# A change to a kernel

A Trainium2 kernel in raw Bass. Each change is traced through the code before it is run; then its result is given, and at the end why.

## The inputs

From the reference program:

~~~python
kernel_name = 'mk_conv_attn_hybrid_d2_conv_nhwc128_r4_824e5c'
~~~

The reference program's inputs, by name, type and shape:

~~~text
x: float32 [16, 16, 16, 32]
L0_conv_w_qkv: float32 [32, 384]
L0_conv_w_out: float32 [128, 32]
L0_conv_b_out: float32 [32]
L0_conv_g_ln: float32 [32]
L0_conv_b_ln: float32 [32]
L1_attn_Wq: float32 [32, 32]
L1_attn_Wk: float32 [32, 32]
L1_attn_Wv: float32 [32, 32]
L1_ffn_W: float32 [32, 32]
L1_ffn_V: float32 [32, 32]
L1_ffn_gamma: float32 [32]
L1_ffn_beta: float32 [32]
~~~

## The kernel

This version passes the check below. Parts that the changes do not touch are left out, as marked.

~~~python
from contextlib import ExitStack
import numpy as np
import concourse.bass as bass
from concourse import mybir
ALU = mybir.AluOpType
ACT = mybir.ActivationFunctionType
F32 = mybir.dt.float32
BF16 = mybir.dt.bfloat16
I32 = mybir.dt.int32
AX_X = mybir.AxisListType.X
P = 128
def conv_attn_rnn(nc, x, w_qkv, w_out, b_out, g_ln, b_ln, w_q, w_k, w_v, w_ffn, v_ffn, gamma, beta, out):
# ... lines 13 to 26 left out
    STRIDE = 4
    CHUNKS = T // STRIDE
    WARM = 11
# ... lines 30 to 32 left out
    RPC = R // CHAINS
# ... lines 34 to 36 left out
    with ExitStack() as ctx:
        def sb(name, shape, dt=F32):
            return ctx.enter_context(nc.sbuf_tensor(name, shape, dt))
# ... lines 40 to 42 left out
        bank = [pair[i // 2][:, i % 2] for i in range(4)]
# ... lines 44 to 46 left out
        bank += [opair[:, 0], opair[:, 1]]
        x_tok = sb("x_tok", [P, HALVES, R, G, C])
        wqk4 = sb("wqk4", [P, 2 * P])
        wqk4_b = sb("wqk4_b", [P, 2 * P], BF16)
        wout_sb = sb("wout_sb", [P, C])
        wout_sum = sb("wout_sum", [P, 1])
        wout_c = sb("wout_c", [P, C])
        wout_bd = sb("wout_bd", [P, HEADS, C])
        wv_t = sb("wv_t", [P, 2, 2, C])
        proj = sb("proj", [P, HEADS, 4 * C + 2])
        brow = sb("brow", [P, C])
        bsum = sb("bsum", [P, 1])
        gln_bc = sb("gln_bc", [P, C])
        bln_bc = sb("bln_bc", [P, C])
        w_raw = sb("w_raw", [C, 3 * P + 5 * C + 2])
        small4 = sb("small4", [P, 5 * C + 2])
        gam4 = small4[:, 5 * C:5 * C + 1]
        bet4 = small4[:, 5 * C + 1:5 * C + 2]
        small_bd = sb("small_bd", [P, 5, G, C])
        w3_bd = sb("w3_bd", [P, 3 * P])
# ... lines 67 to 73 stand in the diff
        rep_id = sb("rep_id", [C, G, C])
        negid_b = sb("negid_b", [P, P], BF16)
        mask_sum = sb("mask_sum", [P, P + 1])
        blockmask = mask_sum[:, 0:P].rearrange("p (h c) -> p h c", h=HEADS)
        groupavg = sb("groupavg", [P, G, C])
        ones_f = sb("ones_f", [P, 1])
        halfneg = sb("halfneg", [P, 8])
        rows32 = sb("rows32", [P, C], BF16)
        sel_q = sb("sel_q", [P, HALVES, HEADS, C], BF16)
        sel_k = sb("sel_k", [P, P], BF16)
        sel_s = sb("sel_s", [P, HALVES, P], BF16)
        mask_ts = sb("mask_ts", [P, P], BF16)
        mask_st = sb("mask_st", [P, P], BF16)
        gn_stats = sb("gn_stats", [P, R, 6])
        gn_mv = sb("gn_mv", [P, R, 2])
        gn_log = sb("gn_log", [P, R])
        gn_rs = sb("gn_rs", [P, R])
        xnT = sb("xnT", [P, R, TW])
        xnT_b = sb("xnT_b", [P, R, TW], BF16)
        xn1 = sb("xn1", [P, R, HALVES, G, 2 * C])
# ... lines 94 to 165 left out
        s_xn1 = sem("s_xn1")
# ... lines 167 to 232 left out
        s_full = sem("s_full")
# ... lines 234 to 247 left out
        def place(s):
            at = (s - WARM) // STRIDE
            return (s - WARM) % STRIDE, at, max(0, -at)
# ... lines 251 to 276 left out
        def _(sp):
# ... lines 278 to 293 left out
            for n, w in enumerate((gamma, beta)):
                at = 3 * P + 5 * C + n
                sp.dma_start(w_raw[:, at:at + 1], w.rearrange("(c a) -> c a", a=1)).then_inc(s_wsmall, 16)
            def residual_out(r):
# ... lines 298 to 301 left out
                for h in range(HALVES):
                    at = (r % RPC) * CHUNKS + h * (CHUNKS // 2)
                    sp.dma_start(resid[at:at + CHUNKS // 2, r // RPC].rearrange("j m g c -> j m (g c)"),
# ... lines 305 to 316 left out
        def _(pool):
# ... lines 318 to 334 left out
            def gn_cast(r):
                pool.wait_ge(s_xnT, r + 1)
                pool.tensor_copy(xnT_b[:, r], xnT[:, r]).then_inc(s_xnTb, 1)
            def tnT_cast(r):
                pool.wait_ge(s_tnT, r + 1)
                pool.tensor_copy(tnT_b[:, r], tnT[:, r]).then_inc(s_tnTb, 1)
            def residual_bias(r):
                pool.wait_ge(s_lnp, 32)
                pool.wait_ge(s_x[r], 16 * HALVES)
                pool.tensor_tensor(xb[:, r].rearrange("p (h g) c -> p h g c", h=HALVES), x_tok[:, :, r],
                                   bln_bc[:, None, None, :].broadcast_to([P, HALVES, G, C]), ALU.add).then_inc(s_xb, 1)
            def permutation():
                link(pool.memset(perm[:], 0.0))
                select(perm[:], ALU.not_equal, 1.0, 0, [[-1, STRIDE], [-STRIDE, P // STRIDE]]).then_inc(s_perm, 1)
            def triangles():
                link(pool.memset(mask_ts[:], 0.0))
                link(select(mask_ts[:], ALU.is_ge, MASKED, 0, [[-1, P]]))
                link(pool.memset(mask_st[:], 0.0))
                select(mask_st[:], ALU.is_ge, MASKED, 0, [[1, P]], -1).then_inc(s_tri, 1)
            def values_pad():
                pool.memset(v1[:, :, :, :, C + 1:], 0.0)
                pool.memset(v1[:, :, :, :, C:C + 1], 1.0).then_inc(s_pad, 1)
            def averages():
                link(pool.memset(groupavg[:], 0.0))
                for g in range(G - 1):
                    link(select(groupavg[:], ALU.not_equal, 1.0 / G, -C * g, [[0, G], [-1, C]]))
                select(groupavg[:], ALU.not_equal, 1.0 / G, -C * (G - 1), [[0, G], [-1, C]]).then_inc(s_const, 1)
            def heads(r):
                pool.wait_ge(s_z4, 2 * (r + 1))
                w = heads_of(r)
                link(pool.tensor_tensor(w[:, :, 0], w[:, :, 0], w[:, :, 1], ALU.add))
                w = w[:, :, 0].rearrange("p i (h a n) -> p i h a n", h=HALVES, a=2)
                pool.tensor_tensor(z[:, r].rearrange("p (h i a) c -> p i h a c", h=HALVES, i=2),
                                   w[:, :, :, :, 0:C], w[:, :, :, :, C:2 * C], ALU.add).then_inc(s_z, 1)
            def scale_heads(r):
                pool.wait_ge(s_lnp, 32)
                pool.wait_ge(s_z, r + 1)
                link(pool.tensor_tensor(zg[:, r], z[:, r], gln_bc[:, None, :].broadcast_to([P, 8, C]), ALU.mult))
            def bc(t):
                return t[:, :, None].broadcast_to([P, G * HALVES, C])
            def residual_in(r):
                pool.wait_ge(s_xb, r + 1)
                pool.wait_ge(s_rs[0], r + 1)
                link(pool.tensor_tensor(zg[:, r], zg[:, r], bc(ln_rs[:, 0, r]), ALU.mult))
                pool.tensor_tensor(t1[:, r], zg[:, r], xb[:, r], ALU.add).then_inc(s_t1, 1)
            def add_attention(r):
                pool.wait_ge(s_attn, r + 1)
                pool.tensor_tensor(t2[:, r], attn[:, r], t1[:, r], ALU.add).then_inc(s_t2, 1)
            def center_2(r):
                pool.wait_ge(s_mean, r + 1)
                pool.tensor_tensor(tc[:, 1, r], t2[:, r], bc(ln_mean[:, 2, r]), ALU.subtract).then_inc(s_sqin[2], 1)
            def normalize_2(r):
                pool.wait_ge(s_ve[2], r + 1)
                link(pool.tensor_tensor(ln_rs[:, 2, r], ln_ve[:, 2, r], halfneg[:], ALU.pow))
# ... lines 389 to 427 stand in the diff
            pool.memset(state[:, :, 0:STRIDE - 1], 0.0).then_inc(s_kept, 1)
            for c in range(CHAINS):
                rr = slice(c * RPC, (c + 1) * RPC)
                pool.wait_ge(s_y[c], STEPS)
                pool.tensor_tensor(diff[:, rr], warm[:, WARM - 1, rr, 1:CHUNKS], ys[:, STRIDE - 1, rr, 0:CHUNKS - 1],
                                   ALU.subtract).then_inc(s_diff, 1)
            with step_by_step(pool):
                with pool.Fori(0, CHUNKS) as j:
                    pool.wait_ge(s_state, (j + 1) * STRIDE + 1)
                    pool.tensor_copy(ys[:, :, :, bass.ds(j, 1)],
                                     state[:].rearrange("p r m -> p m r")[:, :, :, None]).then_inc(s_kept, 1)
        @block.scalar
        def _(act):
            def evac(dst, src, ready, n, done):
                act.wait_ge(ready, n)
                act.copy(dst, src).then_inc(done, 1)
            act.preload_act_table_set("natural_log_exp_and_others")
            def wqk_cast():
                evac(wqk4_b[:], bank[0][:, 0:2 * P], s_rep, 1, s_wqkb)
            def wqk_out():
                evac(wqk4[:], bank[0][:, 0:2 * P], s_rep, 1, s_wqk4)
            def sel_out_qk():
                act.wait_ge(s_rows32, 1)
                n = HALVES * HEADS
                act.copy(sel_q[:].rearrange("p h e c -> p (h e) c"), rows32[:, 0:n, None].broadcast_to([P, n, C]))
                act.copy(sel_k[:], rows32[:, n:n + 1].broadcast_to([P, P])).then_inc(s_sel, 1)
            def sel_out_s():
                act.wait_ge(s_rows32, 1)
                act.copy(sel_s[:], rows32[:, 0:HALVES, None].broadcast_to([P, HALVES, P])).then_inc(s_sel, 1)
            def gn_cast(r):
                act.wait_ge(s_xnT, r + 1)
                act.copy(xnT_b[:, r], xnT[:, r]).then_inc(s_xnTb, 1)
            def gn(r):
                act.wait_ge(s_gnve, r + 1)
                act.activation(gn_log[:, r:r + 1], gn_mv[:, r, 1:2], ACT.Ln, bias=eps_c[:, 0:1]).then_inc(s_gnlog, 1)
                act.wait_ge(s_gnlog, r + 1)
                act.activation(gn_rs[:, r:r + 1], gn_log[:, r:r + 1], ACT.Exp, scale=-0.5).then_inc(s_gnrs, 1)
            def weights_out():
                act.wait_ge(s_wpe, 3)
                act.activation(score_bd[:], bank[7][:, 0:P], ACT.Copy, scale=ATTN_SCALE)
                act.copy(w3_bd[:], bank[7][:, P:4 * P]).then_inc(s_wts, 1)
            def xn1_out(r):
                evac(xn1[:, r, :, :, 0:C], xbank[r][:, 0:256].rearrange("p (h g c) -> p h g c", h=2, g=G),
                     s_xnk, r + 1, s_xn1)
            def exp_a(r, g):
                act.wait_ge(s_qk, r * G + g + 1)
                act.activation(eqk[:, r, g], bank[g][:], ACT.Exp).then_inc(s_expA, 1)
# ... lines 475 to 480 left out
            def square_z(r):
                act.wait_ge(s_z, r + 1)
                act.activation(sq[:, 0, r], z[:, r], ACT.Square).then_inc(s_sq[0], 1)
            def gram_out(r):
                evac(gram[:, r].rearrange("p b n -> p (b n)"), gbank[r][:, 0:2 * P], s_gram, r + 1, s_gramS)
            def tnT_out(r):
                evac(tnT[:, r], tbank[r][:, 0:TW], s_T, r + 1, s_tnT)
            def uTb_out(r):
                evac(uT_b[:, r], bank[4][:, 0:TW], s_u, r + 1, s_uTb)
            def uT_out(r):
                evac(uT[:, r], bank[4][:, 0:TW], s_u, r + 1, s_uT)
            def v1_out(r):
                evac(v1[:, r, :, :, 0:C], bank[4][:, 256:512].rearrange("p (h g c) -> p h g c", h=2, g=G),
                     s_u, r + 1, s_v1)
            def values_out(r):
                evac(pvT[:, r], vbank[r][:].rearrange("p (b t) -> p b t", b=2), s_pv, 2 * (r + 1), s_pvT)
            def exp_b(r, g):
                act.wait_ge(s_st, r * G + g + 1)
                if g == 0:
                    act.wait_ge(s_out, 2 * (r + 1))
                act.activation(probsT[:, r, g], bank[g][:, 0:3 * P], ACT.Exp).then_inc(s_expB, 1)
            def tn2T_out(r):
                evac(tn2T[:, r], wbank[r][:, 0:TW], s_T2, r + 1, s_tn2T)
            def ffn_out(r):
                evac(wxT[:, r], wbank[r][:, 0:TW], s_wx, r + 1, s_wxS)
            logs = [0]
            def rstd(n, r):
                act.wait_ge(s_ve[n], r + 1)
                act.activation(ln_log[:, n, r], ln_sum[:, n, r], ACT.Ln, bias=eps_c[:, 0:1], scale=1.0 / C).then_inc(s_log, 1)
                logs[0] += 1
                act.wait_ge(s_log, logs[0])
                act.activation(ln_rs[:, n, r], ln_log[:, n, r], ACT.Exp, scale=-0.5).then_inc(
                    s_rs_l if n == 2 else s_rs[n], 1)
            def sigmoid_table():
                act.activation(table_in[:], halfneg[:, 0:1], ACT.Sigmoid)
            def all_out():
                evac(w_all[:], bank[1][:, 0:P], s_wall, 1, s_wallS)
            def square_1(r):
                square(1, tc[:, 0], r)
            def square_2(r):
# ... lines 521 to 628 stand in the diff
                for c in range(CHAINS):
                    rr = slice(c * RPC, (c + 1) * RPC)
                    dst = warm[:, s, rr, j0:CHUNKS] if s < WARM else ys[:, s - WARM, rr, :]
                    if s == 0:
                        if c == 0:
                            act.wait_ge(s_rows, 2)
                        act.wait_ge(s_bnsc, 1)
                        act.wait_ge(s_wxS, R)
                        act.activation(warm[:, 0, rr, j0:j0 + CHUNKS].rearrange("p r (h j) -> p r h j", h=HALVES),
                                       wxT[:, rr].rearrange("p r (h m j) -> p m r h j", h=HALVES, m=STRIDE)[:, m],
                                       ACT.Sigmoid, bias=bn_sc[:, 7:8], scale=bn_sc[:, 4:5]).then_inc(s_y[c], 1)
                        continue
                    else:
                        act.wait_ge(s_pre[c], s)
                        src = part(c, s)
                    act.activation(dst, src, ACT.Sigmoid).then_inc(s_y[c], 1)
            store(act, slice(G // 2, G), slice(2, STRIDE), 5)
            with step_by_step(act):
                with act.Fori(0, CHUNKS) as j:
# ... lines 648 to 652 left out
        def _(dve):
# ... lines 654 to 658 left out
            dve.memset(idle_b[:], 1.0).then_inc(s_idle, 1)
# ... lines 660 to 672 left out
            def gn_stats_of(r):
                dve.wait_ge(s_xT, r + 1)
                link(dve.bn_stats(gn_stats[:, r], xbank[r][:, 0:TW]))
                dve.bn_aggr(gn_mv[:, r], gn_stats[:, r]).then_inc(s_gnve, 1)
            def gn_apply(r):
                dve.wait_ge(s_gnrs, r + 1)
                dve.tensor_scalar(xnT[:, r], xbank[r][:, 0:TW], gn_mv[:, r, 0:1], gn_rs[:, r:r + 1],
                                  ALU.subtract, ALU.mult).then_inc(s_xnT, 1)
            def weights_1():
# ... lines 682 to 686 left out
                dve.tensor_tensor(wout_bd[:], wout_c[:, None, :].broadcast_to([P, HEADS, C]), blockmask[:],
                                  ALU.mult).then_inc(s_wprep, 1)
            def bias_rows():
                dve.wait_ge(s_const, 1)
                dve.wait_ge(s_wout, 32)
                for b in range(2):
                    dve.tensor_tensor(ctxo[:, b, :, 2 * C:2 * C + 2],
                                      blockmask[:, 0:2, 0:1].rearrange("p h o -> p o h").broadcast_to([P, G, 2]),
                                      blockmask[:, 2:4, 0:1].rearrange("p h o -> p o h").broadcast_to([P, G, 2]), ALU.add)
                link(dve.tensor_reduce(bsum[:], brow[:], AX_X, ALU.add))
                link(dve.tensor_scalar(bsum[:], bsum[:], 1.0 / C, None, ALU.mult))
                for a in range(2):
                    at = 2 * C * a + C
                    dve.tensor_scalar(proj[at:at + 1, 0, 2 * C * a:2 * C * a + C], brow[at:at + 1, :], bsum[at:at + 1, 0:1],
                                      None, ALU.subtract)
                    ins = dve.memset(proj[at:at + 1, :, 4 * C + a:4 * C + a + 1], 1.0)
                ins.then_inc(s_brow, 1)
            def weights_2():
                dve.wait_ge(s_wpe, 1)
                dve.tensor_copy(wv_t[:, :, 0, :], bank[7][:, None, 0:C].broadcast_to([P, 2, C])).then_inc(s_wev, 1)
            def weights_3():
                dve.wait_ge(s_wpe, 2)
                for a in range(2):
                    for f in range(2):
                        at = 2 * C * a + C * f
                        ins = dve.tensor_copy(proj[2 * C * a:2 * C * a + C, f::2, at:at + C],
                                              bank[7][2 * C * a:2 * C * a + C, 0:P].rearrange("p (e c) -> p e c", e=HEADS)[:, f::2])
                ins.then_inc(s_wev, 1)
            def weights_4():
                dve.wait_ge(s_small4, 1)
                dve.tensor_tensor(small_bd[:], small4[:, 0:5 * C].rearrange("p (n c) -> p n c", n=5)[:, :, None, :]
                                  .broadcast_to([P, 5, G, C]), blockmask[:, None].broadcast_to([P, 5, G, C]),
                                  ALU.mult).then_inc(s_wprep, 1)
            def recurrence_start():
                dve.wait_ge(s_small4, 1)
                link(dve.tensor_reduce(vsum[:, 0:1], small4[:, 4 * C:5 * C], AX_X, ALU.add))
                dve.scalar_tensor_tensor(out=vsum[:, 1:2], in0=vsum[:, 0:1], scalar=FIRST, in1=bet4,
                                         op0=ALU.mult, op1=ALU.add)
                dve.memset(warm[:, :, :, 0:LEAD], 0.0).then_inc(s_rows, 1)
            def max_a(r, i):
                dve.wait_ge(s_maxA, r * G + 2 * i + 2)
                dve.tensor_reduce(max_b16[:, r, 2 * i:2 * i + 2, 0:HALVES * HEADS],
                                  pair[i][:, :, 0:256].rearrange("p g (n d) -> p g n d", d=C), AX_X, ALU.max)
                dve.tensor_reduce(max_b16[:, r, 2 * i:2 * i + 2, HALVES * HEADS], pair[i][:, :, 256:512],
                                  AX_X, ALU.max).then_inc(s_redA, 1)
            def shift_a(r):
                dve.wait_ge(s_negA, r + 1)
                dve.tensor_copy(ashift[:, r], neg_bank(r)[:, 384:]).then_inc(s_shA, 1)
            def contexts(r):
# ... lines 736 to 741 left out
                dve.tensor_tensor(ctxo[:, r % 2, :, 0:2 * C].rearrange("p (b a) n -> p b a n", b=2),
                                  m[:, :, 0:4 * C].rearrange("p b (a n) -> p b a n", a=2),
                                  rk[:, :, :, None].broadcast_to([P, 2, 2, 2 * C]), ALU.mult).then_inc(s_ctxS, 1)
            def heads(r, i):
# ... lines 746 to 749 left out
                dve.tensor_tensor(heads_of(r)[:, i].rearrange("p f (k s c) -> p f k s c", k=4, s=2),
                                  o[:, :, :, 0:2 * C].rearrange("p f k (s c) -> p f k s c", s=2),
                                  rq[:, :, :, :, None].broadcast_to([P, 2, 4, 2, C]), ALU.mult).then_inc(s_z4, 1)
            def bc(t):
                return t[:, :, None].broadcast_to([P, G * HALVES, C])
            def variance(n, r):
# ... lines 756 to 768 left out
            def normalize(n, r):
# ... lines 770 to 778 left out
            def gain(r):
                dve.wait_ge(s_t1, r + 1)
                center(1, t1, r, s_sqin[1])
            def max_b(r, i):
                dve.wait_ge(s_maxB, r * G + 2 * i + 2)
                dve.tensor_reduce(smax_b[:, r, 2 * i:2 * i + 2, 0], pair[i][:, :, 0:P], AX_X, ALU.max)
                dve.tensor_reduce(smax_b[:, r, 2 * i:2 * i + 2, 1], pair[i][:, :, P:3 * P],
                                  AX_X, ALU.max).then_inc(s_redB, 1)
            def shift_b(r):
                dve.wait_ge(s_negB, r + 1)
                dve.tensor_copy(sshift[:, r], bank[5 if r else 7][:, 0:P]).then_inc(s_shB, 1)
            def attend(r):
                dve.wait_ge(s_pvk, r + 1)
                pv = vbank[r][:].rearrange("p (k n) -> p k n", n=2 * C)
                link(dve.reciprocal(psum_r[:, r], pv[:, :, C]))
                dve.tensor_tensor(attn[:, r], pv[:, :, 0:C], bc(psum_r[:, r]), ALU.mult).then_inc(s_attn, 1)
            def add_attention(r):
                dve.wait_ge(s_attn, r + 1)
                link(dve.tensor_tensor(t2[:, r], attn[:, r], t1[:, r], ALU.add))
            def gain_2(r):
                center(2, t2, r, s_sqin_l)
            def mean_2(r):
                dve.wait_ge(s_t2, r + 1)
                mean(2, t2, r).then_inc(s_mean, 1)
            def moments_out():
# ... lines 804 to 890 stand in the diff
            dve.scalar_tensor_tensor(out=products[:], in0=bank[7][:, 0:P].rearrange("p (g c) -> p g c", g=G), scalar=1.0,
                                     in1=small4[:, 3 * C:4 * C][:, None, :].broadcast_to([P, G, C]),
                                     op0=ALU.mult, op1=ALU.mult, accum_out=bn_sc[:, 1:2])
            link(dve.tensor_scalar(bn_sc[:, 3:4], bank[7][:, P:P + 1], bn_sc[:, 2:3], ROWS * EPS, ALU.mult, ALU.add))
            dve.tensor_tensor(bn_sc[:, 0:1], bn_sc[:, 1:2], bn_sc[:, 3:4], ALU.add).then_inc(s_bnve, 1)
            dve.wait_ge(s_bnrs, 1)
            link(dve.scalar_tensor_tensor(out=bn_sc[:, 4:5], in0=bn_sc[:, 5:6], scalar=ROWS ** 0.5, in1=gam4,
                                          op0=ALU.mult, op1=ALU.mult))
            dve.scalar_tensor_tensor(out=bn_sc[:, 7:8], in0=bn_sc[:, 4:5], scalar=bn_sc[:, 2:3], in1=vsum[:, 1:2],
                                     op0=ALU.mult, op1=ALU.add).then_inc(s_bnsc, 1)
            dve.scalar_tensor_tensor(out=bn_sc[:, 6:7], in0=bn_sc[:, 4:5], scalar=bn_sc[:, 2:3], in1=bet4,
                                     op0=ALU.mult, op1=ALU.add).then_inc(s_bnsc, 1)
            dve.wait_ge(s_bnsc, 2)
            dve.wait_ge(s_wxS, R)
            def seed(s):
                if s >= 4:
                    for c in range(CHAINS):
                        dve.wait_ge(s_y[c], s - 2)
                dve.tensor_scalar(parts[s][:, :, 0:RPC * CHUNKS].rearrange("p c (r h j) -> p c r h j", r=RPC, h=HALVES),
                                  wxT[:].rearrange("p (c r) (h m j) -> p m c r h j", c=CHAINS, h=HALVES, m=STRIDE)
                                  [:, place(s)[0]], bn_sc[:, 4:5], bn_sc[:, 6:7], ALU.mult, ALU.add).then_inc(s_seed, 1)
            dve.wait_ge(s_full, 1)
# ... lines 913 to 926 left out
            residual(3, slice(0, 1), 4).then_inc(s_fin, 1)
            residual(3, slice(1, 2), 5).then_inc(s_fin, 1)
            dve.wait_ge(s_diff, CHAINS)
            link(dve.tensor_reduce(worst[:, 0:1], diff[:].rearrange("p r j -> p (r j)"), AX_X, ALU.max,
                                   apply_absolute_value=True))
            dve.tensor_scalar(worst[:, 1:2], worst[:, 0:1], AGREE, None, ALU.is_gt).then_inc(s_worst, 1)
            dve.wait_ge(s_votes, 1)
            dve.tensor_copy(again[:], vote_bank[0:1, 0:1]).then_inc(s_flag, 1)
            with step_by_step(dve):
                for m in range(STRIDE):
                    ins = dve.tensor_scalar(wxn[:, m].rearrange("p r (h j) -> p r h j", h=HALVES),
                                            wxT[:].rearrange("p r (h m j) -> p m r h j", h=HALVES, m=STRIDE)[:, m],
                                            bn_sc[:, 4:5], bn_sc[:, 6:7], ALU.mult, ALU.add)
                ins.then_inc(s_wxn, 1)
                dve.wait_ge(s_stored, 16 * STORES)
                for m in range(STRIDE):
                    residual(m, both, 5 + m + 1).then_inc(s_fin, 1)
        @block.tensor
        def _(pe):
# ... lines 946 to 952 stand in the diff
                if r == 0:
                    pe.wait_ge(s_ident, 2)
                if r == 3:
                    pe.wait_ge(s_xn1, 2)
                for h in range(HALVES):
                    ins = pe.transpose(xbank[r][:, h * P:(h + 1) * P], x_tok[:, h, r].rearrange("p g c -> p (g c)"),
                                       ident[:])
                ins.then_inc(s_xT, 1)
            def x_back(r):
                pe.wait_ge(s_xnT, r + 1)
                for h in range(HALVES):
                    ins = pe.transpose(xbank[r][:, h * P:(h + 1) * P], xnT[:, r, h * P:(h + 1) * P], ident[:])
                ins.then_inc(s_xnk, 1)
            def qk_weights():
                pe.wait_ge(s_wraw, 16)
                pe.matmul(bank[0][:, 0:2 * P], rep, w_raw[:, 0:2 * P], start=True, stop=True).then_inc(s_rep, 1)
            def value_weights():
                pe.wait_ge(s_wraw, 16)
                pe.wait_ge(s_ident, 2)
                pe.transpose(bank[7][:, 0:C], w_raw[:, 2 * P:3 * P], ident[0:C, 0:C]).then_inc(s_wpe, 1)
# ... lines 973 to 978 left out
            def small_rows():
                pe.wait_ge(s_wsmall, 16 * 7)
                pe.wait_ge(s_wev, 2)
                pe.matmul(bank[7][:, 0:5 * C + 2], rep, w_raw[:, 3 * P:], start=True, stop=True).then_inc(s_rep, 1)
            def small_blocks():
# ... lines 984 to 989 left out
            def max_a(r, i):
# ... lines 991 to 1004 left out
            def neg_a(r):
                if r == 0:
                    pe.wait_ge(s_wev, 1)
                if r == 1:
                    pe.wait_ge(s_xn1, R)
# ... lines 1010 to 1016 left out
            def queries(r, i):
                pe.wait_ge(s_redA, 2 * r + i + 1)
                for g in (2 * i, 2 * i + 1):
                    pe.matmul(bank[g][:, 0:256], rows(wqk4, g)[:, 0:P], rows(xnT, g)[:, r, :],
                              start=True, stop=True)
            def keys(r, i):
                for h in range(HALVES):
                    for g in (2 * i, 2 * i + 1):
                        pe.matmul(bank[g][:, 256 + h * P:256 + (h + 1) * P], rows(xnT, g)[:, r, h * P:(h + 1) * P],
                                  rows(wqk4, g)[:, P:2 * P], start=False, stop=True, skip_group_check=True)
            def shifts_a(r, i):
# ... lines 1028 to 1035 left out
                for g in gs:
                    pe.matmul(bank[g][:, 256:512].rearrange("p (h n) -> p h n", h=HALVES), rows(sel_k, g)[:],
                              rows(ashift, g)[:, r, None, :].broadcast_to([C, HALVES, P]),
                              start=False, stop=True, skip_group_check=True).then_inc(s_qk, 1)
            def grams(r, b):
                if r == 0:
                    pe.wait_ge(s_xn1, 1)
                else:
                    pe.wait_ge(s_xn1, r + 1)
# ... lines 1045 to 1055 left out
            def contexts(r):
# ... lines 1057 to 1066 left out
            def outs(r, i):
                pe.wait_ge(s_ctxS, r + 1)
                if r == 0 and i == 0:
                    pe.wait_ge(s_wts, 1)
                    pe.wait_ge(s_xn1, 3)
# ... lines 1072 to 1076 left out
                for a in range(2):
                    for h in range(HALVES):
                        for f in range(2):
                            at = slice(2 * C * f, 2 * C * (f + 1))
                            ins = pe.matmul(opair[:, f, n * (2 * h + a):n * (2 * h + a + 1)],
                                            eqk[at, r, 2 * i + a, h * P:(h + 1) * P], ctxo[at, r % 2, 2 * i + a, :],
                                            start=True, stop=True)
                ins.then_inc(s_out, 1)
            def turn(r):
# ... lines 1086 to 1098 left out
            def project(r):
# ... lines 1100 to 1107 left out
            def max_b(r, i):
# ... lines 1109 to 1127 left out
            def neg_b(r):
# ... lines 1129 to 1138 left out
            def scores(r, i):
# ... lines 1140 to 1147 left out
            def masks(r, i):
                for g in (2 * i, 2 * i + 1):
                    for ks in range(HALVES):
                        pe.matmul(bank[g][:, 256 * ks:256 * ks + P], ident_b[:], mask_st[:],
                                  start=False, stop=True, skip_group_check=True)
            def shifts_b(r, i):
# ... lines 1154 to 1157 left out
                for ks in range(HALVES):
                    for qs in range(ks, HALVES):
                        at = 256 * ks + (qs - ks) * P
                        for g in gs:
                            ins = pe.matmul(bank[g][:, at:at + P], rows(sel_s, g)[:, qs], rows(sshift, g)[:, r],
# ... lines 1163 to 1165 left out
            def values(r, b):
# ... lines 1167 to 1188 left out
            def turn_2(r):
# ... lines 1190 to 1215 left out
                if r == 0:
                    pe.wait_ge(s_expB, R * G)
                for h in range(HALVES):
                    ins = pe.matmul(bank[0][:, 0:P + 1], tn2[:, r, h, 0:P], tn2[:, r, h, :],
                                    start=(r == 0 and h == 0), stop=(r == R - 1 and h == HALVES - 1))
                if r == R - 1:
                    ins.then_inc(s_gram2, 1)
            def ffn_moments():
                pe.wait_ge(s_moments, 1)
                pe.wait_ge(s_wallS, 1)
                pe.matmul(bank[7][:, 0:P + 1], w_all[:], moments[:], start=True, stop=True).then_inc(s_bnp, 1)
            def ffn(r):
                pe.wait_ge(s_tn2T, r + 1)
                pe.matmul(wbank[r][:, 0:TW], wT_bd, tn2T[:, r], start=True, stop=True).then_inc(s_wx, 1)
            pe.wait_ge(s_idle, 1)
            awake(7)
            awake(7)
            awake(7)
            awake(7)
            awake(7)
# ... lines 1236 to 1390 stand in the diff
                j0 = place(s)[2]
                for c in range(CHAINS):
                    rr = slice(c * RPC, (c + 1) * RPC)
                    src = warm[:, s - 1, rr, j0:CHUNKS] if s <= WARM else ys[:, s - 1 - WARM, rr, :]
                    pe.wait_ge(s_y[c], s)
                    if c == 0:
                        pe.wait_ge(s_seed, s)
                    pe.matmul(part(c, s), vT_bd, src, start=False, stop=True,
                              skip_group_check=True).then_inc(s_pre[c], 1)
                if s > WARM:
                    if s == STEPS - 1:
                        pe.wait_ge(s_fin, 1)
                    for c in range(CHAINS):
                        ins = back(s - WARM - 1, c)
                    ins.then_inc(s_yT, 1)
            for c in range(CHAINS):
                pe.wait_ge(s_y[c], STEPS)
                back(STRIDE - 1, c).then_inc(s_yT, 1)
            pe.wait_ge(s_worst, 1)
            pe.matmul(vote_bank[0:1, 0:1], worst[:, 1:2], ones_f[:], start=True, stop=True).then_inc(s_votes, 1)
# ... lines 1411 to 1442 left out
~~~

## The check

Each version is built for the chip and then run in the instruction-level simulator with its race detector on. The run must end, and the outputs must be finite and agree with the reference within bounds. A version can fail by a data race, a semaphore race, a deadlock, NaN or inf, wrong values, a read of memory that it has not written, or a refusal by the build. The simulator fills memory that was never written with NaN and refuses most reads of bytes that still belong to an earlier tile.

## Change 1, to the kernel above

~~~diff
--- before.py
+++ after.py
@@ -67,7 +67,7 @@
         wvT_bd, wT_bd, vT_bd = (w3_bd[:, n * P:(n + 1) * P] for n in range(3))
         score_bd = sb("score_bd", [P, P])
         table_in = sb("table_in", [P, 1])
-        idle_b = sb("idle_b", [P, 512], BF16)
+        idle_b = sb("idle_b", [P, P], BF16)
         ident = sb("ident", [P, P])
         ident_b = sb("ident_b", [P, P], BF16)
         perm = sb("perm", [P, STRIDE, P // STRIDE])
@@ -389,39 +389,39 @@
                 pool.tensor_tensor(tn2[:, r, :, 0:P].rearrange("p h (g c) -> p h g c", g=G),
                                    tc[:, 1, r].rearrange("p (h g) c -> p h g c", g=G),
                                    bc(ln_rs[:, 2, r]).rearrange("p (h g) c -> p h g c", g=G), ALU.mult).then_inc(s_tn[1], 1)
+            gn_cast(1)
             block_diagonal()
-            averages()
+            gn_cast(2)
+            gn_cast(3)
             residual_bias(0)
             residual_bias(1)
-            gn_cast(1)
-            gn_cast(2)
+            residual_bias(2)
+            residual_bias(3)
+            permutation()
+            triangles()
+            values_pad()
+            averages()
             heads(0)
-            gn_cast(3)
-            triangles()
             scale_heads(0)
             residual_in(0)
             heads(1)
             scale_heads(1)
             residual_in(1)
             tnT_cast(0)
-            values_pad()
             heads(2)
-            residual_bias(2)
             scale_heads(2)
             residual_in(2)
             tnT_cast(1)
-            residual_bias(3)
-            permutation()
             heads(3)
             scale_heads(3)
             residual_in(3)
             tnT_cast(2)
+            tnT_cast(3)
             add_attention(0)
             center_2(0)
-            tnT_cast(3)
+            normalize_2(0)
             add_attention(1)
             center_2(1)
-            normalize_2(0)
             normalize_2(1)
             pool.wait_ge(s_bnve, 1)
             pool.tensor_tensor(bn_sc[:, 5:6], bn_sc[:, 0:1], halfneg[:, 0:1], ALU.pow).then_inc(s_bnrs, 1)
@@ -521,108 +521,108 @@
                 square(2, tc[:, 1], r)
             def small4_out():
                 evac(small4[:], bank[7][:, 0:5 * C + 2], s_rep, 2, s_small4)
-            sel_out_qk()
             gn(0)
             wqk_cast()
-            sel_out_s()
             gn_cast(0)
             wqk_out()
             gn(1)
+            sel_out_qk()
+            sel_out_s()
+            gn(2)
             xn1_out(0)
             xn1_out(1)
-            gn(2)
             gn(3)
+            xn1_out(2)
             exp_a(0, 0)
             exp_a(0, 1)
-            xn1_out(2)
             exp_a(0, 2)
             exp_a(0, 3)
+            xn1_out(3)
             small4_out()
+            weights_out()
             gram_out(0)
-            xn1_out(3)
-            weights_out()
             exp_a(1, 0)
             exp_a(1, 1)
             exp_a(1, 2)
             exp_a(1, 3)
             gram_out(1)
-            square_z(0)
             exp_a(2, 0)
             exp_a(2, 1)
             exp_a(2, 2)
+            exp_a(2, 3)
+            square_z(0)
+            gram_out(2)
             rstd(0, 0)
-            exp_a(2, 3)
-            gram_out(2)
+            exp_a(3, 0)
             square_1(0)
-            square_z(1)
-            rstd(1, 0)
-            rstd(0, 1)
-            exp_a(3, 0)
-            tnT_out(0)
             exp_a(3, 1)
             exp_a(3, 2)
+            rstd(1, 0)
             exp_a(3, 3)
+            square_z(1)
+            tnT_out(0)
+            gram_out(3)
+            rstd(0, 1)
             uTb_out(0)
-            square_1(1)
-            gram_out(3)
             uT_out(0)
             v1_out(0)
+            exp_b(0, 0)
+            exp_b(0, 1)
+            square_1(1)
+            exp_b(0, 2)
+            exp_b(0, 3)
             square_z(2)
             rstd(1, 1)
+            tnT_out(1)
             rstd(0, 2)
-            tnT_out(1)
-            exp_b(0, 0)
-            exp_b(0, 1)
-            exp_b(0, 2)
+            uTb_out(1)
+            uT_out(1)
+            v1_out(1)
             square_1(2)
-            uTb_out(1)
-            exp_b(0, 3)
-            uT_out(1)
+            square_z(3)
             rstd(1, 2)
-            v1_out(1)
-            square_z(3)
-            rstd(0, 3)
             tnT_out(2)
-            values_out(0)
             exp_b(1, 0)
             exp_b(1, 1)
             uTb_out(2)
             exp_b(1, 2)
             exp_b(1, 3)
+            uT_out(2)
+            v1_out(2)
+            rstd(0, 3)
+            values_out(0)
             square_1(3)
-            uT_out(2)
             rstd(1, 3)
-            v1_out(2)
             tnT_out(3)
             exp_b(2, 0)
             exp_b(2, 1)
             uTb_out(3)
             exp_b(2, 2)
             exp_b(2, 3)
+            uT_out(3)
+            v1_out(3)
             values_out(1)
-            uT_out(3)
             square_2(0)
+            tn2T_out(0)
             exp_b(3, 0)
             exp_b(3, 1)
-            v1_out(3)
             exp_b(3, 2)
+            exp_b(3, 3)
+            ffn_out(0)
+            values_out(2)
             square_2(1)
-            values_out(2)
-            exp_b(3, 3)
             values_out(3)
             square_2(2)
-            tn2T_out(0)
-            ffn_out(0)
             tn2T_out(1)
+            rstd(2, 2)
+            ffn_out(1)
             square_2(3)
-            rstd(2, 2)
             rstd(2, 3)
             all_out()
             sigmoid_table()
-            ffn_out(1)
             tn2T_out(2)
+            ffn_out(2)
             tn2T_out(3)
-            ffn_out(2)
             ffn_out(3)
             for s in range(STEPS):
                 m, at, j0 = place(s)
@@ -804,87 +804,80 @@
                 dve.wait_ge(s_gram2, 1)
                 dve.tensor_tensor(moments[:], bank[0][:, 0:P + 1], mask_sum[:], ALU.mult).then_inc(s_moments, 1)
             gn_stats_of(0)
-            weights_2()
             gn_apply(0)
             gn_stats_of(1)
             gn_apply(1)
+            gn_stats_of(2)
             max_a(0, 0)
             max_a(0, 1)
-            gn_stats_of(2)
+            weights_2()
+            gn_apply(2)
+            shift_a(0)
             gn_stats_of(3)
-            shift_a(0)
-            gn_apply(2)
             weights_1()
+            bias_rows()
             gn_apply(3)
-            bias_rows()
             weights_3()
             max_a(1, 0)
+            max_a(1, 1)
             weights_4()
-            max_a(1, 1)
+            shift_a(1)
+            recurrence_start()
             contexts(0)
-            shift_a(1)
             heads(0, 0)
             max_a(2, 0)
+            max_a(2, 1)
+            shift_a(2)
             heads(0, 1)
-            max_a(2, 1)
             contexts(1)
-            shift_a(2)
-            variance(0, 0)
             heads(1, 0)
             max_a(3, 0)
+            max_a(3, 1)
+            shift_a(3)
             heads(1, 1)
-            max_a(3, 1)
+            variance(0, 0)
+            contexts(2)
             gain(0)
-            contexts(2)
             variance(1, 0)
+            heads(2, 0)
+            normalize(1, 0)
+            heads(2, 1)
             variance(0, 1)
-            shift_a(3)
-            normalize(1, 0)
-            heads(2, 0)
-            gain(1)
-            heads(2, 1)
-            variance(1, 1)
             max_b(0, 0)
             max_b(0, 1)
+            shift_b(0)
+            gain(1)
             contexts(3)
-            shift_b(0)
+            heads(3, 0)
+            variance(1, 1)
+            normalize(1, 1)
+            heads(3, 1)
             variance(0, 2)
-            normalize(1, 1)
-            heads(3, 0)
+            max_b(1, 0)
             gain(2)
-            heads(3, 1)
+            max_b(1, 1)
+            shift_b(1)
             variance(1, 2)
-            max_b(1, 0)
-            max_b(1, 1)
+            normalize(1, 2)
             variance(0, 3)
-            normalize(1, 2)
-            shift_b(1)
+            max_b(2, 0)
             gain(3)
+            max_b(2, 1)
+            shift_b(2)
             attend(0)
-            max_b(2, 0)
-            max_b(2, 1)
             variance(1, 3)
+            normalize(1, 3)
             mean_2(0)
-            normalize(1, 3)
-            shift_b(2)
             max_b(3, 0)
             max_b(3, 1)
+            shift_b(3)
             attend(1)
-            shift_b(3)
+            variance(2, 0)
             mean_2(1)
-            variance(2, 0)
-            recurrence_start()
-            variance(2, 1)
             attend(2)
             add_attention(2)
             gain_2(2)
-            attend(3)
-            add_attention(3)
-            gain_2(3)
-            variance(2, 2)
-            variance(2, 3)
-            normalize(2, 2)
-            normalize(2, 3)
+            variance(2, 1)
             moments_out()
             dve.wait_ge(s_bnp, 1)
             link(dve.tensor_scalar(bn_sc[:, 2:3], bank[7][:, P:P + 1], -1.0 / ROWS, None, ALU.mult))
@@ -946,7 +939,7 @@
             def rows(t, g):
                 return t[C * g:C * (g + 1)]
             def awake(at):
-                pe.matmul(bank[at][:], idle_b[:, 0:P], idle_b[:], start=True, stop=True)
+                pe.matmul(bank[at][:], idle_b[:], idle_b[:, 0:1].broadcast_to([P, 512]), start=True, stop=True)
             rep = rep_id[:].rearrange("p g c -> p (g c)")
             def x_in(r):
                 pe.wait_ge(s_x[r], 16 * HALVES)
@@ -1236,155 +1229,162 @@
             awake(7)
             x_in(0)
             qk_weights()
-            value_weights()
             x_in(1)
+            awake(7)
+            x_in(2)
+            awake(7)
+            awake(7)
             x_back(0)
             max_a(0, 0)
             max_a(0, 1)
-            x_in(2)
             x_back(1)
             awake(7)
             awake(7)
+            value_weights()
+            pe.wait_ge(s_xn1, 1)
+            awake(4)
+            awake(4)
+            queries(0, 0)
+            awake(4)
+            awake(4)
+            queries(0, 1)
+            neg_a(0)
+            x_back(2)
+            keys(0, 0)
             x_in(3)
-            awake(7)
-            neg_a(0)
-            queries(0, 0)
-            queries(0, 1)
             keys(0, 1)
-            keys(0, 0)
             shifts_a(0, 0)
             shifts_a(0, 1)
-            x_back(2)
             projection()
+            max_a(1, 0)
+            max_a(1, 1)
             x_back(3)
-            max_a(1, 0)
+            small_rows()
             grams(0, 0)
-            small_rows()
             grams(0, 1)
-            max_a(1, 1)
             queries(1, 0)
+            queries(1, 1)
+            neg_a(1)
+            small_blocks()
             contexts(0)
-            small_blocks()
-            neg_a(1)
-            queries(1, 1)
             keys(1, 0)
+            keys(1, 1)
             shifts_a(1, 0)
+            shifts_a(1, 1)
             outs(0, 0)
-            keys(1, 1)
-            shifts_a(1, 1)
             max_a(2, 0)
+            max_a(2, 1)
+            outs(0, 1)
             grams(1, 0)
-            outs(0, 1)
             grams(1, 1)
-            max_a(2, 1)
             queries(2, 0)
+            queries(2, 1)
+            neg_a(2)
             contexts(1)
-            neg_a(2)
-            queries(2, 1)
+            keys(2, 0)
             keys(2, 1)
-            keys(2, 0)
             shifts_a(2, 0)
+            shifts_a(2, 1)
             outs(1, 0)
-            shifts_a(2, 1)
             max_a(3, 0)
-            awake(5)
+            max_a(3, 1)
             outs(1, 1)
             grams(2, 0)
-            max_a(3, 1)
             grams(2, 1)
+            queries(3, 0)
+            queries(3, 1)
+            neg_a(3)
             contexts(2)
-            neg_a(3)
-            queries(3, 1)
+            keys(3, 0)
             keys(3, 1)
-            queries(3, 0)
-            keys(3, 0)
+            shifts_a(3, 0)
+            shifts_a(3, 1)
             outs(2, 0)
-            shifts_a(3, 0)
+            outs(2, 1)
+            grams(3, 0)
+            grams(3, 1)
             turn(0)
-            shifts_a(3, 1)
-            outs(2, 1)
             project(0)
-            grams(3, 0)
+            contexts(3)
             max_b(0, 0)
             max_b(0, 1)
-            grams(3, 1)
-            contexts(3)
+            scores(0, 0)
+            masks(0, 0)
             neg_b(0)
-            scores(0, 0)
             scores(0, 1)
-            outs(3, 0)
             masks(0, 1)
-            masks(0, 0)
-            turn(1)
             shifts_b(0, 0)
             shifts_b(0, 1)
+            outs(3, 0)
+            turn(1)
+            project(1)
             outs(3, 1)
-            project(1)
             max_b(1, 0)
             max_b(1, 1)
-            values(0, 0)
-            values(0, 1)
             scores(1, 0)
+            masks(1, 0)
+            neg_b(1)
             scores(1, 1)
-            neg_b(1)
+            masks(1, 1)
             turn(2)
-            masks(1, 1)
-            masks(1, 0)
             shifts_b(1, 0)
             shifts_b(1, 1)
             project(2)
+            values(0, 0)
+            max_b(2, 0)
+            values(0, 1)
+            max_b(2, 1)
             values_back(0)
-            max_b(2, 0)
-            max_b(2, 1)
-            values(1, 0)
-            values(1, 1)
             scores(2, 0)
+            masks(2, 0)
+            neg_b(2)
             scores(2, 1)
-            neg_b(2)
             masks(2, 1)
             turn(3)
-            masks(2, 0)
             shifts_b(2, 0)
+            shifts_b(2, 1)
             project(3)
-            shifts_b(2, 1)
+            values(1, 0)
             max_b(3, 0)
+            values(1, 1)
             max_b(3, 1)
             values_back(1)
             scores(3, 0)
             masks(3, 0)
             neg_b(3)
             scores(3, 1)
+            masks(3, 1)
+            turn_2(0)
             shifts_b(3, 0)
-            masks(3, 1)
             shifts_b(3, 1)
             values(2, 0)
+            ffn(0)
             values(2, 1)
             values(3, 0)
             values_back(2)
             values(3, 1)
             values_back(3)
+            turn_2(1)
+            ffn(1)
+            awake(3)
+            awake(3)
             ffn_all()
             gram_2(0)
-            turn_2(0)
-            ffn(0)
             gram_2(1)
-            turn_2(1)
-            awake(2)
-            ffn(1)
-            awake(6)
             gram_2(2)
             turn_2(2)
-            awake(2)
-            awake(2)
+            awake(3)
+            ffn(2)
             gram_2(3)
             turn_2(3)
-            ffn(2)
+            awake(3)
             ffn_moments()
             ffn(3)
+            awake(3)
             for at in (0, 1, 2, 3, 5):
                 awake(at)
             pe.wait_ge(s_wxS, R)
-            pe.matmul(bank[4][:], idle_b[:, 0:P], idle_b[:], start=True, stop=True).then_inc(s_full, 1)
+            pe.matmul(bank[4][:], idle_b[:], idle_b[:, 0:1].broadcast_to([P, 512]), start=True, stop=True).then_inc(s_full, 1)
             def back(m, c):
                 return pe.transpose(turned(m)[:, c], ys[:, m, c * RPC:(c + 1) * RPC].rearrange("p r j -> p (r j)"), ident[:])
             for s in range(1, STEPS):
~~~

### Trace

1. Diff in order:
- `idle_b` shrinks from [P, 512] to [P, P] BF16.
- Pool list: `gn_cast`, `residual_bias`, `permutation`, `triangles`, `values_pad`, `averages` move earlier; `tnT_cast(3)` and `normalize_2(0)` move up. Touches xnT_b, xb, perm, masks, v1, s_xnTb, s_const.
- ACT list: `sel_out_*`, `gn(2)`, `xn1_out`, `exp_a`/`exp_b`, `rstd`, `square_*`, `tn2T_out`, `ffn_out` are reordered. Touches banks 0-4 and 7, wbank, vbank, s_log, s_rs, s_ve.
- DVE list: reordered, `recurrence_start` moved up, and the span shrinks from 87 to 80 lines. Touches attn, t2, tc, s_attn, s_ve, s_sqin.
- `awake`: the moving operand becomes `idle_b[:, 0:1].broadcast_to([P, 512])`.
- PE list: reordered, with awakes on banks 4 and 3 in place of some on 2, 5 and 6; the `s_full` matmul gets the same broadcast operand.

2. `idle_b`. `dve.memset(idle_b[:], 1.0).then_inc(s_idle, 1)` writes all 128 columns, and PE waits `pe.wait_ge(s_idle, 1)` before the first `awake(7)`. The stationary operand is [128,128] and the moving operand is a step-0 dimension of 512, so the output is 128 x 512 fp32, one 2 KiB bank. Partitions come from dim 0 with a row step, and the repeat is a later element step of 0, consistent with the rule in the Trainium skill's SBUF page that every later dim steps along the partition. Size, dtype and initialisation close.

3. Early PE. Could `x_in(3)` hang? It has `if r == 3: pe.wait_ge(s_xn1, 2)`. The second increment is `xn1_out(1)` on ACT, waiting s_xnk >= 2, from `x_back(1)`. PE issues `x_back(1)` well before `x_in(3)`. On ACT, `gn(2)` precedes `xn1_out(0)` and needs s_gnve >= 3, from `gn_stats_of(2)`, which needs s_xT >= 3 from `x_in(2)`. PE issues `x_in(2)` before `x_back(0)`. DVE places `gn_stats_of(2)` after `gn_apply(1)`, which needs only `gn(1)`. No cycle appears.

4. `neg_a(0)` waits s_wev >= 1 from `weights_2()`, which waits s_wpe >= 1 from `value_weights()`. PE now issues `value_weights()` after `x_back(1)` and before `neg_a(0)`. DVE runs `weights_2()` after `max_a(0, 1)`, whose s_maxA comes from PE's `max_a(0, *)`, earlier still. This closes. `neg_a(1)` waits s_xn1 >= R = 4: ACT's `xn1_out(3)` stands before `small4_out()` and needs `x_back(3)`, which PE issues before `neg_a(1)`.

5. `awake(4)` follows `pe.wait_ge(s_xn1, 1)`. Whether bank 4 is `xbank[0]` is in left-out lines. The later awakes on bank 3 write where `exp_b(3, 3)` reads `bank[3][:, 0:3 * P]`; the wait in `values` that could order them is also left out. Neither place gives a finding from printed lines.

6. DVE list by name, since seven lines vanished. Which calls have no counterpart on the plus side? Old tail: `attend(2)`, `add_attention(2)`, `gain_2(2)`, `attend(3)`, `add_attention(3)`, `gain_2(3)`, `variance(2, 2)`, `variance(2, 3)`, `normalize(2, 2)`, `normalize(2, 3)`, `moments_out()`. New tail: `attend(2)`, `add_attention(2)`, `gain_2(2)`, `variance(2, 1)`, `moments_out()`. So `attend(3)`, `add_attention(3)`, `gain_2(3)`, `variance(2, 2)`, `variance(2, 3)`, `normalize(2, 2)` and `normalize(2, 3)` are gone: exactly seven. Has another engine taken them over? Pool has `add_attention(0)`, `center_2(0)`, `normalize_2(0)` and the same three for 1, then `pool.wait_ge(s_bnve, 1)`. Nothing for r = 2 or 3 there. ACT defines no such calls in its list. The work is not moved but dropped.

7. Which waits went with these calls? ACT keeps `rstd(2, 2)` and `rstd(2, 3)`. Its first line is `act.wait_ge(s_ve[n], r + 1)`: for r = 2, s_ve[2] >= 3. The body of `variance` is left out, but the surviving calls with n = 2 are `variance(2, 0)` and `variance(2, 1)`. Pool's `normalize_2(r)` waits `s_ve[2]` at r + 1, so one count per call: 1 after r = 0, 2 after r = 1. The total ends at 2. The wait for 3 is never met.

8. Does ACT reach it? Preceding it are `square_2(2)`, after `gain_2(2)`, which survives, then `tn2T_out(1)`, needing `turn_2(1)`, which PE issues after `values_back(3)`. `values_out(3)` needs only PE values and precedes. `square_2(1)` uses Pool's `center_2(1)`, which waits s_mean >= 2 from `mean_2(1)`, present on DVE. So ACT can arrive at `rstd(2, 2)`, and it stops there.

9. Follow the chain. After `rstd(2, 2)` ACT has `ffn_out(1)`, `square_2(3)`, `rstd(2, 3)`, `all_out()`. `all_out()` is the one that increments s_wallS. PE's `ffn_moments()` waits `pe.wait_ge(s_wallS, 1)`, so s_bnp stays 0 and DVE rests at `dve.wait_ge(s_bnp, 1)`, or earlier at `dve.wait_ge(s_gram2, 1)` in `moments_out()`. s_bnve is then never raised, and Pool stops at `pool.wait_ge(s_bnve, 1)`. All four engines stand, and no output of the recurrence is stored.

10. Could a different failure come first? PE's `gram_2(2)` reads `tn2[:, 2]`, which `normalize(2, 2)` used to write. The leading lines of `gram_2` are left out; if they wait on the tn count, PE stops there, else the read would meet unwritten bytes. `gram_2` increments s_gram2 only at r = R - 1. A wait on the normalized tile is the natural content, since the tile's writer is on another engine. That read is possible only without such a wait; the stop at `rstd(2, 2)` does not depend on it.

11. Weighing: the certain fault is the missing DVE work for r = 2 and 3 in the last layer norm, with ACT left waiting for s_ve[2] >= 3 while only two increments exist. Bank reuse by the moved awakes remains a lesser possibility, as do the unseen first lines of `gram_2`. The forecast is a hang that ends in a deadlock report.

Verdict before the run: it deadlocks (chance of passing: 2 in 100).

### Result

The version deadlocked.

~~~text
DeadlockException: Deadlock detected!
simulate(): machine quiescent with 37 timeline(s) still parked — deadlock:
  core 0 I-1853: parked on SemWait { wait: SyncWait { sync_type: semaphore, id: 168, ant_name: Some("s_tn_l"), wait_mode: sem_ge_imm, wait_value: Some(1), wait_reg: None }, receive_overhead_ns: 29 }
  core 0 I-255: parked on SemWait { wait: SyncWait { sync_type: semaphore, id: 198, ant_name: Some("s_bnve"), wait_mode: sem_ge_imm, wait_value: Some(1), wait_reg: None }, receive_overhead_ns: 35 }
  core 0 I-513: parked on SemWait { wait: SyncWait { sync_type: semaphore, id: 159, ant_name: Some("s_ve2"), wait_mode: sem_ge_imm, wait_value: Some(3), wait_reg: None }, receive_overhead_ns: 8 }
[cut]
~~~

## Trying a fix

Steps 6 and 7 found this. The message's s_ve2 wait for 3 is `rstd(2, 2)` after only two variance calls; s_bnve at 1 is the Pool wait of step 9. The s_tn_l wait for 1 is likely PE's `gram_2(2)`, left without `normalize(2, 2)`.

~~~diff
--- before.py
+++ after.py
@@ -879,4 +879,11 @@
             gain_2(2)
             variance(2, 1)
+            attend(3)
+            add_attention(3)
+            gain_2(3)
+            variance(2, 2)
+            variance(2, 3)
+            normalize(2, 2)
+            normalize(2, 3)
             moments_out()
             dve.wait_ge(s_bnp, 1)
~~~

The seven calls return in their old order, so s_ve[2] reaches 4 and the last two tiles are normalized. `variance(2, 3)` likely needs `square_2(3)`, which follows `ffn_out(1)`; PE issues `ffn(1)` before `gram_2(0)`, so no cycle appears there. The main risk is a second fault that the hang hid: left-out waits guarding the moved `awake(3)` and `awake(4)` or the reordered bank uses. Neither shows a fault in printed lines, so a pass is more likely. Chance of passing: 82 in 100.

The patched version passed the check.

The run confirms that the seven calls were missing and that the kept reordering, moved `awake` calls included, passes with them; it was not run on a chip. The patch cures the fault by restoring work and its increments, and gives up only their omission. The count of 4 for `s_ve[2]` and the need of `variance(2, 3)` for `square_2(3)` rest on left-out lines. No run tested the reordered hunks one by one.

## Why change 1 failed

The rule comes from the code: a semaphore wait ends only if the program holds enough increments. Before the change each row `r` had its `variance(2, r)` in the DVE list, so every `rstd(2, r)` on ACT had its producer. A chip would be harmed too: the skill's hang page names an unsatisfiable set of semaphore waits as a cause of kernel hangs (not run).

The trace in hindsight. The forecast was right. Steps 6 and 7 decided it: the name-by-name recount of the DVE tail, then the count of increments against the wait.

Step 1 is incomplete in "reordered, and the span shrinks from 87 to 80 lines": it does not say that seven calls are dropped. The hunk lengths 87 and 80 are right, and step 6 supplies the names. Step 1 is wrong in listing `averages` among the Pool calls that move earlier: it moves from before `residual_bias(0)` to after `values_pad()`, which has no part in the failure. The same item is wrong for `residual_bias(0)` and `residual_bias(1)`, which stood before `gn_cast(1)` and now follow `gn_cast(3)`; this has no part in it either.

Step 7's one count per call rested on the left-out body of `variance`; the parked wait agrees with it. Step 10's doubt over `gram_2` is likely settled: the parked wait on `s_tn_l` fits PE stopping before the read. Step 5 rested on left-out lines; the patched version keeps those awakes and passes in the simulator.

To carry over. When a per-engine call list is reordered by hand, match removed and added calls by name, and for each call that vanished compare the increments left with the highest value that any engine still waits for, and look for code that still reads what the call wrote.
